# A change to a kernel

A Trainium2 kernel in raw Bass. Each change is traced through the code before it is run; then its result is given, and at the end why.

## The inputs

From the reference program:

~~~python
kernel_name = 'mk_gnn_resnorm_d4_gnn_r16_a645b5'
~~~

The reference program's inputs, by name, type and shape:

~~~text
x: float32 [3125, 64]
src: int32 [100000]
dst: int32 [100000]
edge_attr_4: float32 [100000, 4]
edge_type_9: int32 [100000]
node_vec: float32 [3125]
L0_gnn_Wq: float32 [64, 64]
L0_gnn_bq: float32 [64]
L0_gnn_Wk: float32 [64, 64]
L0_gnn_bk: float32 [64]
L0_gnn_Wv: float32 [64, 64]
L0_gnn_bv: float32 [64]
L0_gnn_Wo: float32 [64, 64]
L0_gnn_bo: float32 [64]
L0_gnn_Wf: float32 [64, 64]
L0_gnn_bf: float32 [64]
L0_gnn_gamma: float32 [64]
L0_gnn_beta: float32 [64]
L1_gnn_W: float32 [64, 64]
L1_gnn_We: float32 [3, 64]
L1_gnn_be: float32 [64]
L1_gnn_Wpre: float32 [192, 64]
L1_gnn_bpre: float32 [64]
L1_gnn_Wpost: float32 [832, 64]
L1_gnn_bpost: float32 [64]
L1_gnn_Wih: float32 [64, 192]
L1_gnn_bih: float32 [192]
L1_gnn_Whh: float32 [64, 192]
L1_gnn_bhh: float32 [192]
L2_gnn_W1a: float32 [64, 128]
L2_gnn_b1a: float32 [128]
L2_gnn_W1b: float32 [128, 128]
L2_gnn_b1b: float32 [128]
L2_gnn_W2a: float32 [128, 128]
L2_gnn_b2a: float32 [128]
L2_gnn_W2b: float32 [128, 128]
L2_gnn_b2b: float32 [128]
L2_gnn_Wlin: float32 [128, 64]
L2_gnn_blin: float32 [64]
L3_gnn_weights: float32 [3, 18, 64, 64]
L3_gnn_biases: float32 [3, 18, 64]
~~~

## The kernel

This version passes the check below. Parts that the changes do not touch are left out, as marked.

~~~python
from contextlib import ExitStack, nullcontext
import concourse.bass as bass
from concourse import mybir
F32 = mybir.dt.float32
BF16 = mybir.dt.bfloat16
I32 = mybir.dt.int32
I16 = mybir.dt.int16
U8 = mybir.dt.uint8
ALU = mybir.AluOpType
ACT = mybir.ActivationFunctionType
X_AXIS = mybir.AxisListType.X
P = 128
N, E, C, R = 3125, 100000, 64, 9
NB = 25
NP = NB * P
NV = N // NB
HEADS, HD = 4, 16
SLOTS = 16
REC = 6
EP, EW = 80, 1250
ROW = 125
NROW = E // ROW
NSTAGE = 2
STEPS = 6400
SP_ = STEPS // P
HI = 25
GW = 512
DIGITS = (0, 3, 8, 11, 16, 19, 22)
BINS = 64
BIG = 1.0e30
EPS = 1e-5
KV = 2 * C + 3
LREC = 8 * SLOTS
GBUF = SLOTS * KV
OWN = 3 * C + 3
GROUPS = [list(range(g, min(g + 4, NB))) for g in range(0, NB, 4)]
PARTS = [(0, 17), (17, 25)]
PAIRS = [list(range(g, min(g + 2, NB))) for g in range(0, NB, 2)]
def build(nc, a, out):
    dram = lambda name, shape, dt=F32: nc.dram_tensor(name, shape, dt, kind="Internal").ap()
# ... lines 41 to 56 left out
    with ExitStack() as ctx:
        sb = lambda name, shape, dt=F32: ctx.enter_context(nc.sbuf_tensor(name, shape, dt))
        sem = lambda name: ctx.enter_context(nc.semaphore(name))
        arena = sb("arena", [P, 26600])
        def at(off, parts, *shape, dt=F32):
            n = 1
            for s in shape:
                n *= s
            v = arena[0:parts, off:off + n]
            if dt != F32:
                v = v.bitcast(dt)
            if len(shape) == 2:
                v = v.rearrange("p (a b) -> p a b", b=shape[1])
            if len(shape) == 3:
                v = v.rearrange("p (a b c) -> p a b c", b=shape[1], c=shape[2])
            return v
# ... lines 73 to 88 left out
        G = [at(0, P, SLOTS, KV), at(GBUF, P, SLOTS, KV)]
# ... lines 90 to 109 left out
        aR = at(20500, P, NB, C)
        mpR = at(22100, P, NB, C)
        sR = at(23700, P, NB, C)
# ... lines 113 to 125 left out
        T1 = sb("T1", [P, NP])
        T2 = sb("T2", [P, NP])
        xN = sb("xN", [P, NB, C])
        x1R = sb("x1R", [P, NB, C])
# ... lines 130 to 169 left out
        ident = sb("ident", [P, P])
# ... lines 171 to 206 left out
        W1 = sb("W1", [C, C])
        Wabm = sb("Wabm", [C + 1, 3 * C])
# ... lines 209 to 211 left out
        edgeB = sb("edgeB", [P, 4, C])
# ... lines 213 to 222 left out
        rowsB = sb("rowsB", [P, 4, C])
        Wrel = sb("Wrel", [C + 1, 2 * R, C])
        tp = ctx.enter_context(nc.psum_tensor("tp", [P, 2, 512], F32))
        mm = ctx.enter_context(nc.psum_tensor("mm", [P, 2, 512], F32))
        l3 = ctx.enter_context(nc.psum_tensor("l3", [P, 3, 512], F32))
        hist = ctx.enter_context(nc.psum_tensor("hist", [P, 512], F32))
# ... lines 229 to 236 left out
        plan_sums, ENDS, BINS_OVER, MAXIMA_T, ROUNDS_OVER = sem("plan_sums"), 1, 2, 3, 4
        info_out, info_in = sem("info_out"), sem("info_in")
        steps_out, steps_in = sem("steps_out"), sem("steps_in")
        tp_full, tp_evac = sem("tp_full"), sem("tp_evac")
        mm_full, mm_evac = sem("mm_full"), sem("mm_evac")
        act_q, act_r = sem("act_q"), sem("act_r")
        stage_out = [sem(f"stage_out{k}") for k in range(NSTAGE)]
        stage_ready, we_spread = sem("stage_ready"), sem("we_spread")
        own_in = sem("own_in")
        x_done, X1, X2, X3 = sem("x_done"), 1, 2, 3
        sums_done, WV, AGG, OUT = sem("sums_done"), 1, 2, 3
        ab_done = sem("ab_done")
        b_out, x2_out, h1_out = sem("b_out"), sem("x2_out"), sem("h1_out")
        z_done = sem("z_done")
        edge_full = sem("edge_full")
        hist_in, hist_oh, hist_mm, hist_done, hist_out = (
            sem(n) for n in ("hist_in", "hist_oh", "hist_mm", "hist_done", "hist_out"))
        cnt_in = sem("cnt_in")
        l3_full, l3_used, final_done, final_out = (sem(n) for n in ("l3_full", "l3_used", "final_done", "final_out"))
        ones_back = sem("ones_back")
# ... lines 257 to 284 left out
        class Gather:
            def __init__(self, name, windows):
                if windows:
                    self.win_ready = sem(name + "_win_ready")
                    self.rec_landed = [sem(f"{name}_rec_landed{u}") for u in range(2)]
                    self.rec_used = sem(name + "_rec_used")
                self.rows_landed = [sem(f"{name}_rows_landed{u}") for u in range(2)]
                self.free = sem(name + "_free")
        LOOP0, LOOP1, LOOP2, LOOP3 = (Gather(f"loop{n}", n != 1) for n in range(4))
        def aligned(engine, begin, end):
            return nc.Fori(begin, end, engines=bass.OrderedEngineSet([engine.engine]),
                           head_slot={engine.engine: 0})
        block = ctx.enter_context(nc.Block())
        NCONST = 13
        NW = 42
        TP_H1 = 8 * len(GROUPS)
        MM_MLP = [1 + k * len(GROUPS) + 3 * len(PAIRS) for k in (3, 5)]
        tmin_small = at(26575, EP, 5, dt=I16)
        dst_next = at(26585, EP, 1, dt=I32)
        descents = at(26586, EP, 2)
        chunk = [at(16250 + 1250 * u, P, EW, dt=I32) for u in range(2)]
        junk_sort = at(18750, P, EW)
        before_m, behind_m, same, same2 = (at(20000 + EP * k, EP, EP) for k in range(4))
        colD, pos_i, ptr_i = (at(20320 + k, EP, 1, dt=I32) for k in range(3))
        colF, ptr_f, rank_f, behind_f, pos_f, next_f, ptr_to = (at(20323 + k, P, 1) for k in range(7))
        recC = at(20330, EP, REC, dt=I32)
        unsorted = sb("unsorted", [P, 1], I32)
        hsrc_q = at(20250, ROW, NROW, dt=I32)
        WMAX = 64 * (NB - 1) + 32 + SLOTS
# ... lines 314 to 326 left out
        S = lambda k: small[:, k, :]
        SI = lambda k: smallI[:, k, :]
        def bc(ap2, n):
            return ap2.unsqueeze(2).to_broadcast([ap2.shape[0], ap2.shape[1], n])
        def bm(ap2, n):
            return ap2.unsqueeze(1).to_broadcast([ap2.shape[0], n, ap2.shape[1]])
        @block.sync
        def _(sp):
# ... lines 335 to 368 left out
            for k, pair in enumerate(PAIRS):
                s, b = k % NSTAGE, slice(pair[0], pair[-1] + 1)
                sp.wait_ge(stage_ready, k + 1)
                dma(kv_rows[:, b, 0:2 * C], stage[:, s, 0:len(pair)]).then_inc(stage_out[s], 16)
            sp.wait_ge(plan_done, RANKS)
            dma(hsrc, a["src"].rearrange("(p n) -> p n", p=ROW)).then_inc(hist_in, 16)
# ... lines 375 to 392 left out
            def lin_rows(i, u):
                return lin_tab[u][bass.ds(i, 1)].rearrange("a p n -> (a p) n")
            def load_index(i, u):
                dma(lin[u][:, 0], lin_rows(i, u)[:, 0:SLOTS]).then_inc(index_in[u], 16)
            def load_attrs(i, u):
                dma(lin[u][:, 1:].rearrange("p k s -> p (k s)"), lin_rows(i, u)[:, SLOTS:]).then_inc(attrs_in[u], 16)
# ... lines 399 to 405 left out
            def load_step(i, u):
                sp.wait_ge(index_used, 2 * i + u + 1)
                load_index(i + 1, u)
                sp.wait_ge(hmin_ready, 2 * i + u + 2)
                load_attrs(i + 1, u)
# ... lines 411 to 430 left out
        def _(pool):
# ... lines 432 to 457 left out
            def gather(dst, table, index):
                return pool.indirect_dma_start(dst, None, table, offs(ap=index, axis=0))
            def scatter(table, index, src, **kw):
                return pool.indirect_dma_start(table, offs(ap=index, axis=0), src, None, **kw)
# ... lines 462 to 524 left out
            with aligned(pool, 0, pairs) as i:
                for u in range(2):
                    word = pool.value_load(stepW[0:1, bass.ds(2 * i + u, 1)], min_val=0, max_val=WMAX)
                    left = word & 31
                    pool.wait_ge(index_in[u], 16 * (i + 1))
                    pool.wait_ge(LOOP1.free, 2 * i + u + 1)
                    pool.sem_inc(pool_steps, 1)
                    for s in range(SLOTS):
                        with (pool.If(left >= s + 1) if s else nullcontext()):
                            gather(G1[u][:, s], b_tab, row_of[u][:, s:s + 1]).then_inc(LOOP1.rows_landed[u], 16)
            pool.wait_ge(x_done, X2)
            big = pool.value_load(totI[0:1, 2:3], min_val=0, max_val=1)
            with pool.If(big > 0):
# ... lines 538 to 540 left out
                gather_loop(LOOP2, G1, x2_tab)
                pool.wait_ge(tp_evac, TP_H1)
                for b in range(NB):
                    scatter(h1_tab, infoR[:, b, 0:1], h1R[:, b]).then_inc(h1_out, 16)
# ... lines 545 to 550 left out
            for b in range(NB):
                pool.wait_ge(final_done, 1 + sum(hi <= b for _, hi in PARTS))
                scatter(out, infoR[:, b, 0:1], sumL3[:, b], bounds_check=N - 1, oob_is_err=False).then_inc(
                    final_out, 16)
            pool.wait_ge(final_out, 16 * NB)
        @block.tensor
        def _(pe):
            ring = {"tp": 0, "mm": 0}
            def transpose_group(aps):
                k = ring["tp"]
                if k >= 2:
                    pe.wait_ge(tp_evac, k - 1)
                for j, ap in enumerate(aps):
                    last = pe.transpose(tp[0:ap.shape[1], k % 2, j * P:(j + 1) * P], ap, ident[:])
                last.then_inc(tp_full, 1)
                ring["tp"] = k + 1
            def transpose_all(src, w=None):
                for g in GROUPS:
                    transpose_group([src(b) for b in g])
                pe.wait_ge(tp_evac, ring["tp"])
            def product_group(parts):
                k = ring["mm"]
                if k >= 2:
                    pe.wait_ge(mm_evac, k - 1)
                for rows, cols, terms in parts:
                    for t, (l, r) in enumerate(terms):
                        last = pe.matmul(mm[0:rows, k % 2, cols[0]:cols[1]], l, r,
                                         start=(t == 0), stop=(t == len(terms) - 1))
                last.then_inc(mm_full, 1)
                ring["mm"] = k + 1
            cols = lambda b: slice(b * P, (b + 1) * P)
# ... lines 582 to 586 left out
            with pe.If(flag > 0):
                with pe.Fori(0, EW) as i:
                    pe.wait_ge(column_ready, i + 1)
                    pe.matmul(l3[:, 2, 0:P], colF.to_broadcast([P, P]), ident[:], start=True, stop=True).then_inc(
                        column_spread, 1)
            pe.wait_ge(consts, NCONST)
            pe.wait_ge(pads_clear, 1)
            pe.wait_ge(x_in, 32)
            transpose_all(lambda b: xN[:, b])
            pe.wait_ge(w_in, 16 * NW)
            for pair in PAIRS:
                product_group([(P, (4 * C * j, 4 * C * (j + 1)), [(T1[0:C + 1, cols(b)], Wkvqf[:])])
                               for j, b in enumerate(pair)])
            pe.wait_ge(edge_full, 1)
            pe.wait_ge(we_spread, 1)
            product_group([(P, (C * j, C * (j + 1)), [(WeB[:, j], Wedge[:])]) for j in range(4)]
                          + [(P, (4 * C, 4 * C + 1), [(ones[0:NV, :], lsum[0:NV, 0:1])]),
                             (3 * SLOTS, (5 * C, 6 * C), [(WeR[:].rearrange("p s k -> p (s k)"), Wedge[:])])])
            pe.wait_ge(plan_done, STARTS)
            pe.matmul(l3[0:P - 1, 1, 0:1], ident[:, 1:P], S(START_)[:, 0:1], start=True, stop=True).then_inc(
                plan_sums, 1)
            pe.wait_ge(plan_done, BINNED)
            pe.matmul(l3[:, 2, 0:BINS], triU[:], own_bin[:], start=True, stop=False)
            pe.matmul(l3[:, 2, 0:BINS], ones[:], reach[:, 1:], start=False, stop=True).then_inc(plan_sums, 1)
            pe.wait_ge(plan_done, MAXIMA)
            pe.transpose(l3[0:NB, 0, 0:P], S(BLKMAX_), ident[:]).then_inc(plan_sums, 1)
            pe.wait_ge(plan_done, ROUNDS)
            pe.matmul(l3[:, 1, 0:NB], bcast[:, 0], triI[:], start=True, stop=True)
            pe.matmul(l3[:, 1, NB:2 * NB], bcast[:, 0], triE[:], start=True, stop=True)
            pe.matmul(l3[:, 1, 2 * NB:3 * NB], bcast[:, 1], ident[0:NB, 0:NB], start=True, stop=True).then_inc(
                plan_sums, 1)
            def clear_counts():
                pe.matmul(l3[:, 0, :], zerosb[:, 0:P], zerosb[:], start=True, stop=True)
            def count_slots(hot):
                for j in range(4):
                    last = pe.matmul(l3[:, 0, :], identB[:], hot[:, j], start=False, stop=True, skip_group_check=True)
                return last
            def transpose_counts(done):
                pe.wait_ge(at_ready, done)
                pe.wait_ge(a_copied, done)
                for c in range(GW // P):
                    last = pe.transpose(tp[:, 0, c * P:(c + 1) * P], packed[:, c * P:(c + 1) * P], ident[:])
                last.then_inc(at_full, 1)
            pe.wait_ge(tp_evac, ring["tp"])
            pe.wait_ge(mm_evac, ring["mm"])
            pe.wait_ge(steps_in, 16)
            pe.wait_ge(oh_ready, 1)
# ... lines 634 to 636 left out
            def count_types(n, g, u):
                pe.wait_ge(hist_oh, g + 2)
                for j in range(8):
                    last = pe.matmul(hist[:, 0:NB * R], oh_lo[:, u, :, j], oh_hi[n][u][:, :, j],
                                     start=False, stop=True, skip_group_check=True)
                last.then_inc(hist_mm, 1)
            pe.drain().then_inc(at_full, 1)
            pairs = pe.value_load(totI[0:1, 0:1], min_val=HI + 1, max_val=STEPS // 2 - 8)
            def step0(i, u, with_hist):
                if True:
                    word = pe.value_load(stepW[0:1, bass.ds(2 * i + u, 1)], min_val=0, max_val=WMAX)
                    new = word & 32
                    pe.wait_ge(ohA_ready, 2 * i + u + 1)
                    count_slots(onehotA).then_inc(ohA_summed, 1)
                    with pe.If(new > 0):
                        pe.wait_ge(a_copied, finished(word))
                        clear_counts()
                    for q in range(3):
                        pe.wait_ge(oh_ready, 6 * i + 3 * u + q + 2)
                        count_slots(onehot[:, (u + q) % 2]).then_inc(oh_summed, 1)
                    with pe.If(new > 0):
                        transpose_counts(finished(word))
                    if with_hist:
                        count_types(0, 2 * i + u, u)
# ... lines 661 to 667 left out
            count_slots(onehotA).then_inc(ohA_summed, 1)
            transpose_counts(NB)
            pe.wait_ge(at_ready, NB + 1)
            pe.wait_ge(sums_done, WV)
            transpose_all(lambda b: sR[:, b])
            pe.wait_ge(ones_back, 1)
            for g in GROUPS:
                product_group([(P, (C * j, C * (j + 1)), [(T1[0:C + 1, cols(b)], Wo[:])])
                               for j, b in enumerate(g)])
            pe.wait_ge(x_done, X1)
            transpose_all(lambda b: x1R[:, b])
            for g in GROUPS:
                product_group([(C, (0, P * len(g)), [(W1[:], T2[0:C, g[0] * P:(g[-1] + 1) * P])])])
            pe.wait_ge(mm_evac, ring["mm"])
            for pair in PAIRS:
                product_group([(P, (4 * C * j, 4 * C * j + 3 * C), [(T1[0:C + 1, cols(b)], Wabm[:])])
                               for j, b in enumerate(pair)])
            def step1(i, u, with_hist):
                pe.wait_ge(attrs_in[u], 16 * (i + 1))
                pe.matmul(tp[0:3 * SLOTS, u, 0:P], eam[u].rearrange("p s k -> p (s k)"), ident[:],
                          start=True, stop=True).then_inc(attrsT_full, 1)
                pe.wait_ge(attrsT_ready, 2 * i + u + 1)
                pe.wait_ge(h_ready, 2 * i + u + 1)
                for j in range(2):
                    last = pe.matmul(mm[:, j, :], eaT[u], Wslots[:, 8 * j:8 * j + 8].rearrange("p s c -> p (s c)"),
                                     start=True, stop=True)
                last.then_inc(edge_terms, 1)
                if with_hist:
                    count_types(1, 2 * i + u + 2 * HI, u)
            pe.wait_ge(mm_evac, ring["mm"])
            pe.wait_ge(w_diag, 1)
            pairs = pe.value_load(totI[0:1, 0:1], min_val=HI + 1, max_val=STEPS // 2 - 8)
# ... lines 700 to 708 left out
            for h in range(2):
                for g in GROUPS:
                    transpose_group([agg[:, b, 2 * h:2 * h + 2].rearrange("p a c -> p (a c)") for b in g])
            pe.wait_ge(tp_evac, ring["tp"])
            for g in GROUPS:
                product_group([(P, (P * j, P * (j + 1)),
# ... lines 715 to 727 left out
            def mlp(Wa, Wb, src, rows):
                transpose_all(src)
                for g in GROUPS:
                    product_group([(P, (0, P * len(g)), [(Wa[:], T1[0:rows, g[0] * P:(g[-1] + 1) * P])])])
                first = ring["mm"] - len(GROUPS)
                for n, g in enumerate(GROUPS):
                    pe.wait_ge(mm_evac, first + n + 1)
                    product_group([(P, (0, P * len(g)), [(Wb[:], T2[:, g[0] * P:(g[-1] + 1) * P])])])
                pe.wait_ge(mm_evac, ring["mm"])
            def conv(c, parts):
                pe.wait_ge(mm_evac, ring["mm"])
                pe.wait_ge(parts_ready, c + 1)
                w = parts.shape[2] * parts.shape[3]
                with pe.Fori(0, 5) as i:
                    for k in range(5):
# ... lines 743 to 748 left out
                        last.then_inc(conv_full, 1)
            pe.wait_ge(x_done, X2)
            big = pe.value_load(totI[0:1, 2:3], min_val=0, max_val=1)
            with pe.If(big < 1):
# ... lines 753 to 760 left out
            for g in GROUPS:
                product_group([(P, (C * j, C * (j + 1)), [(hT[:, cols(b)], Wlin[:])]) for j, b in enumerate(g)])
            pe.wait_ge(x_done, X3)
            transpose_all(lambda b: x1R[:, b])
            for b in range(NB):
# ... lines 766 to 773 left out
        def _(act):
            row = lambda v: v.rearrange("(a n) -> a n", a=1)
            ring = {"tp": 0, "mm": 0, "q": 0}
            def copy_transposed(dst, n, width):
                k = ring["tp"]
                act.wait_ge(tp_full, k + 1)
                act.activation(dst, tp[0:width, k % 2, 0:n], ACT.Copy).then_inc(tp_evac, 1)
                ring["tp"] = k + 1
            def copy_all(dst, width):
                for g in GROUPS:
                    copy_transposed(dst[0:width, g[0] * P:(g[-1] + 1) * P], P * len(g), width)
            def asked():
                act.wait_ge(act_q, ring["q"] + 1)
                ring["q"] += 1
            n = 0
            def w(dst, src):
                nonlocal n
                act.dma_start(dst, src).then_inc(w_in, 16)
                n += 1
# ... lines 793 to 814 left out
                w(t[:], a["L2_gnn_W" + k])
            for j, k in enumerate(("b1a", "b1b", "b2a", "b2b")):
                w(bcol[:, j:j + 1], a["L2_gnn_" + k].rearrange("(n a) -> n a", a=1))
            for j, k in enumerate(("L0_gnn_gamma", "L0_gnn_beta", "L1_gnn_bpre", "L2_gnn_blin")):
                w(rowsB[:, j], row(a[k]).to_broadcast([P, C]))
            w(Wrel[0:C], a["L3_gnn_weights"][2].rearrange("r k n -> k r n"))
            w(Wrel[C:C + 1], a["L3_gnn_biases"][2:3])
            assert n == NW
            copy_all(T1, C)
            act.wait_ge(x_in, 32)
            act.activation(nv[:], nv[:], ACT.Ln, bias=ones[:, 0:1], accum_out=lsum[:, 0:1]).then_inc(edge_full, 1)
            def copy_counts(done):
                act.wait_ge(at_full, done)
                act.activation(packed, l3[:, 0, :], ACT.Copy).then_inc(a_copied, 1)
            def copy_tiles(done):
                act.wait_ge(at_out, 16 * done)
                act.wait_ge(at_full, done + 1)
                act.activation(atS, tp[:, 0, :], ACT.Copy).then_inc(at_ready, 1)
            act.wait_ge(steps_in, 16)
            act.drain().then_inc(at_ready, 1)
            act.drain().then_inc(at_out, 16)
# ... lines 836 to 862 left out
                        copy_tiles(finished(word))
            act.wait_ge(ohA_summed, 2 * pairs + 1)
            copy_counts(NB)
            copy_tiles(NB)
            copy_all(T1, C)
            def std(lo=0, hi=NB):
                asked()
                act.activation(S(STD_)[:, lo:hi], S(VAR_)[:, lo:hi], ACT.Sqrt, bias=epsb[:], scale=1.0 / C).then_inc(
                    act_r, 1)
            std()
            std()
            copy_all(T2, C)
            pairs = act.value_load(totI[0:1, 0:1], min_val=HI + 1, max_val=STEPS // 2 - 8)
            def unpack(i):
                act.wait_ge(pack_split, i + 2)
                act.wait_ge(at_stored, 16 * (i + 1))
                sums = lambda k: edge_sums[:, k, bass.ds(i, 1)]
                act.activation(a_un3[:, 0], digits_of(even_sb)[:, 0:3], ACT.Copy, accum_out=sums(0))
                act.activation(a_un3[:, 1], digits_of(odd_sb)[:, 0:3], ACT.Copy, accum_out=sums(1))
                act.activation(a_un[:, 6 * GW:], digits_of(top_sb)[:, 0], ACT.Copy, accum_out=sums(2))
                act.drain().then_inc(pack_cast, 1)
                act.dma_start(at_tab[bass.ds(i, 1)].rearrange("a p n -> (a p) n"), a_un).then_inc(at_stored, 16)
            def step1(i, u, with_unpack):
                if True:
                    act.wait_ge(attrsT_full, 2 * i + u + 1)
                    act.activation(eaT[u], tp[0:3 * SLOTS, u, 0:P], ACT.Copy).then_inc(attrsT_ready, 1)
                    act.wait_ge(h_ready, 2 * i + u + 2)
                    act.activation(hh[u][:, :, C:2 * C], hh[u][:, :, 0:C], ACT.Square)
                    for dst, bias in ((hmax[u], neg[u]), (hmin[u], pos[u])):
                        for s in range(SLOTS):
                            last = act.activation(dst[:, s], hh[u][:, s, 0:C], ACT.Identity, bias=bias[:, s:s + 1])
                    last.then_inc(hmin_ready, 1)
                if with_unpack:
                    unpack(i)
# ... lines 897 to 912 left out
            asked()
            act.activation(sR, sR, ACT.Tanh).then_inc(act_r, 1)
            std()
            for first in (True, False):
                copy_all(T1, C if first else P)
                for layer in range(2):
                    for g in GROUPS:
                        k = MM_MLP[0 if first else 1] + layer * 7 + g[0] // 4
                        n = P * len(g)
                        act.wait_ge(mm_full, k + 1)
                        act.activation((T2 if layer == 0 else hT)[:, g[0] * P:g[0] * P + n], mm[:, k % 2, 0:n], ACT.Relu,
                                       bias=bcol[:, (0 if first else 2) + layer:(0 if first else 2) + layer + 1]).then_inc(
                                           mm_evac, 1)
                if first:
# ... lines 927 to 943 left out
        def _(dve):
            ring = {"mm": 0, "q": 0, "stage": 0}
            tt, ts, stt, red_ = dve.tensor_tensor, dve.tensor_scalar, dve.scalar_tensor_tensor, dve.tensor_reduce
            d = dve.drain
            def mm_take(fn):
                k = ring["mm"]
                dve.wait_ge(mm_full, k + 1)
                fn(mm[:, k % 2]).then_inc(mm_evac, 1)
                ring["mm"] = k + 1
            def ask(ins):
                ins.then_inc(act_q, 1)
                ring["q"] += 1
                dve.wait_ge(act_r, ring["q"])
# ... lines 957 to 980 left out
            def build_records():
                dve.tensor_copy(rec_sb[:, :, 0], src_sb)
                dve.tensor_copy(rec_sb[:, :, 5], typ_sb)
                dve.tensor_copy(rec_sb[:, :, 1:5], attr_sb.bitcast(I32))
                d()
# ... lines 986 to 1009 left out
                def load_column(i):
                    dve.tensor_copy(colD, dst_sb[:, bass.ds(i, 1)])
                    dve.tensor_copy(colF[0:EP], dst_sb[:, bass.ds(i, 1)])
                    dve.tensor_copy(recC.unsqueeze(1), rec_sb[:, bass.ds(i, 1), :])
                    d().then_inc(column_ready, 1)
# ... lines 1015 to 1062 left out
            for pair in PAIRS:
# ... lines 1064 to 1067 left out
                k = ring["mm"]
                dve.wait_ge(mm_full, k + 1)
                bank = mm[:, k % 2].rearrange("p (b c) -> p b c", c=4 * C)[:, 0:n]
                dve.tensor_copy(stage[:, s, 0:n], bank[:, :, 0:2 * C]).then_inc(stage_ready, 1)
                dve.tensor_copy(ownN[:, pair[0]:pair[-1] + 1, 0:2 * C], bank[:, :, 2 * C:]).then_inc(mm_evac, 1)
                ring["mm"] = k + 1
                ring["stage"] += 1
            dve.wait_ge(mm_full, ring["mm"] + 1)
            dve.tensor_copy(edgeB[:].rearrange("p a c -> p (a c)"), mm[:, ring["mm"] % 2, 0:4 * C])
            dve.tensor_copy(Wslots[:], bm(mm[0:3 * SLOTS, ring["mm"] % 2, 5 * C:6 * C], SLOTS)).then_inc(w_spread, 1)
            ts(lsum[:, 1:2], mm[:, ring["mm"] % 2, 4 * C:4 * C + 1], 1.0 / N, None, op0=ALU.mult).then_inc(mm_evac, 1)
            ring["mm"] += 1
            dve.tensor_copy(ownN[:, :, 2 * C:3 * C], xN[:])
            cmp_row = junk_dve[:, 0:NB * ROW].rearrange("p (b n) -> p b n", n=ROW)
            for g in range(0, NB, 5):
                dve.wait_ge(row_in[g // 5], 16 * 5)
                tt(cmp_row[:, g:g + 5], dstrow[:, g:g + 5], bc(nodeF[:, g:g + 5], ROW), ALU.is_lt)
                d()
                red_(S(CNT_)[:, g:g + 5], cmp_row[:, g:g + 5], X_AXIS, ALU.add)
            d()
            stt(out=S(START_), in0=S(K_), scalar=float(ROW), in1=S(CNT_), op0=ALU.mult, op1=ALU.add).then_inc(plan_done, 1)
# ... lines 1089 to 1245 left out
            def load_word(reg, g):
                w = dve.value_load(stepW[0:1, bass.ds(g, 1)], min_val=0, max_val=WMAX)
                dve.reg_mov(reg, dve.snap(w))
            def expect_rows(u):
                left = dve.snap(word[u]) & 31
                dve.reg_add(landed[u], landed[u], dve.snap(left * 16))
            def wait_rows(L, u):
                dve.wait_ge(L.rows_landed[u], dve.snap(landed[u]))
            def prepare_step(g, u):
                load_word(ahead[u], g + 2)
                expect_rows(u)
            def end_step(u):
                dve.reg_mov(before, word[u])
                dve.reg_mov(word[u], ahead[u])
            def begin_loop(L, windows=True):
                dve.reg_mov(before, 0)
                for u in range(2):
                    dve.reg_mov(landed[u], 0)
                    load_word(word[u], u)
                    if windows:
                        next_window(L, u, block_in(word[u]))
                prepare_step(0, 0)
                if windows:
                    d().then_inc(L.rec_used, 1)
                d().then_inc(L.free, 2)
            def next_window(L, u, blk):
                p_ = small[:, PTR_, bass.ds(blk, 1)]
                ts(win[u][:], p_, float(E), None, op0=ALU.min)
                d()
                tt(p_, p_, small[:, PER_, bass.ds(blk, 1)], ALU.add)
                d().then_inc(L.win_ready, 1)
            def step_head(L, i, u):
                blk = block_in(word[u])
                dve.wait_ge(L.rec_landed[u], 16 * (i + 1))
                next_window(L, u, block_in(ahead[u]))
                r_ = small[:, REM_, bass.ds(blk, 1)]
                stt(out=masks[u], in0=slotF[:], scalar=r_, in1=slotOK[:, bass.ds(blk, 1), :].rearrange("p a s -> p (a s)"),
                    op0=ALU.is_lt, op1=ALU.mult)
                d()
                tt(r_, r_, small[:, PER_, bass.ds(blk, 1)], ALU.subtract)
                return blk
            def reset_loop():
                dve.tensor_copy(S(PTR_), infoR[:, :, 1])
                dve.tensor_copy(S(REM_), S(DEGR_))
# ... lines 1290 to 1300 left out
            def type_hots(n, g, t, u):
                dve.wait_ge(hist_mm, g + 1)
                cols = bass.ds(t, 8)
                tt(oh_lo[:, u], lane_of[n], bm(partB[:, cols], P), ALU.is_equal)
                tt(oh_hi[n][u], code_of[n], bm(codeB[:, cols], NB * R), ALU.is_equal).then_inc(hist_oh, 1)
            def step0(i, u, with_hist):
                blk = step_head(LOOP0, i, u)
                wait_rows(LOOP0, u)
                q_ = ownR[:, bass.ds(blk, 1), 0:C].to_broadcast([P, SLOTS, C])
                tt(prod[:, :, 0:C], G[u][:, :, 0:C], q_, ALU.mult)
                prepare_step(2 * i + u + 1, 1 - u)
                d()
                red_(score[u][:], prod[:, :, 0:C].rearrange("p s (h c) -> p s h c", h=HEADS), X_AXIS, ALU.add)
                d()
                ts(score[u][:], score[u][:], -40.0, 40.0, op0=ALU.max, op1=ALU.min).then_inc(score_ready, 1)
                tt(digit[u], G[u][:, :, 2 * C + 1], masks[u], ALU.mult)
                dve.wait_ge(lin_out[u], 16 * (i + 1))
                ea = rec[u][:].bitcast(F32)
                dve.tensor_copy(row_of[u], G[u][:, :, 2 * C + 2])
                tt(ewm[u], ea[:, :, 4], masks[u], ALU.mult)
                stt(out=relation[u], in0=rec[u][:, :, 5], scalar=1.0, in1=masks[u], op0=ALU.add, op1=ALU.mult)
                ts(neg[u], masks[u], 1.0, BIG, op0=ALU.subtract, op1=ALU.mult)
                ts(pos[u], masks[u], 1.0, -BIG, op0=ALU.subtract, op1=ALU.mult)
                ts(negcode[u], G[u][:, SLOTS - 4:, 2 * C], -1.0, None, op0=ALU.mult)
                d()
                ts(negdigit[u], digit[u][:, SLOTS - 4:], -1.0, None, op0=ALU.mult).then_inc(ohA_operands, 1)
                tt(eam[u], ea[:, :, 1:4], bc(ewm[u], 3), ALU.mult).then_inc(LOOP0.rec_used, 1)
                d().then_inc(lin_ready, 1)
                for q in range(3):
                    dve.wait_ge(oh_summed, 6 * i + 3 * u + q + 1)
                    for j in range(4):
                        s = 4 * q + j
                        last = ts(onehot[:, (u + q) % 2, j], colI, G[u][:, s, 2 * C:2 * C + 1], digit[u][:, s:s + 1],
                                  op0=ALU.is_equal, op1=ALU.mult)
                    last.then_inc(oh_ready, 1)
                if with_hist:
                    type_hots(0, 2 * i + u, 8 * (2 * i + u), u)
                dve.wait_ge(exp_ready, 2 * i + u + 1)
                e_ = weighted[u][:, :, C:C + HEADS]
                tt(e_, expd[u][:], bc(masks[u], HEADS), ALU.mult)
                d()
                tt(weighted[u][:, :, 0:C].rearrange("p s (h c) -> p s h c", h=HEADS),
                   G[u][:, :, C:2 * C].rearrange("p s (h c) -> p s h c", h=HEADS),
                   e_.unsqueeze(3).to_broadcast([P, SLOTS, HEADS, HD]), ALU.mult)
                end_step(u)
                d().then_inc(LOOP0.free, 1)
                red_(red[:, 0:C + HEADS], weighted[u].rearrange("p s c -> p c s"), X_AXIS, ALU.add)
                d()
                v_ = accV[:, bass.ds(blk, 1), :]
                tt(v_, v_, red[:, 0:C + HEADS].unsqueeze(1), ALU.add)
                d()
            pairs = dve.value_load(totI[0:1, 0:1], min_val=HI + 1, max_val=STEPS // 2 - 8)
            with aligned(dve, 0, HI) as i:
                for u in range(2):
                    step0(i, u, True)
            with aligned(dve, HI, pairs) as i:
                for u in range(2):
                    step0(i, u, False)
            dve.wait_ge(LOOP0.rec_landed[0], 16 * (pairs + 1))
            dve.wait_ge(at_full, NB + 1)
            dve.wait_ge(at_out, 16 * (NB + 1))
            flat3 = lambda ap: ap.rearrange("p b c -> p (b c)")
            scr = prod.rearrange("p s c -> p (s c)")[:, 0:NB * C].rearrange("p (b c) -> p b c", c=C)
            def layernorm(dst, src, lo=0, hi=NB):
                dst, src, tmp = dst[:, lo:hi], src[:, lo:hi], scr[:, lo:hi]
                mu, var, std = (S(k)[:, lo:hi] for k in (MU_, VAR_, STD_))
                red_(mu, src, X_AXIS, ALU.add)
                d()
                ts(mu, mu, 1.0 / C, None, op0=ALU.mult)
                d()
                tt(src, src, bc(mu, C), ALU.subtract)
                d()
                tt(tmp, src, src, ALU.mult)
                d()
                red_(var, tmp, X_AXIS, ALU.add)
                ask(d())
                dve.reciprocal(std, std)
                d()
                tt(dst, src, bc(std, C), ALU.mult)
                d()
            zp = small[:, ZP_:ZP_ + 4, :].rearrange("p a b -> p (a b)").rearrange("p (b h) -> p b h", h=HEADS)
            ts(zp, accV[:, :, C:], 1.0, None, op0=ALU.add)
            d()
            dve.reciprocal(zp, zp)
            d()
            tt(sR.rearrange("p b (h c) -> p b h c", h=HEADS), accV[:, :, 0:C].rearrange("p b (h c) -> p b h c", h=HEADS),
               zp.unsqueeze(3).to_broadcast([P, NB, HEADS, HD]), ALU.mult).then_inc(sums_done, 1)
            dve.memset(T1[C:C + 1], 1.0)
            dve.memset(T2[C:C + 1], 1.0).then_inc(ones_back, 1)
            own = lambda k: ownR[:, :, k * C:(k + 1) * C]
            for g in GROUPS:
                n = len(g)
                mm_take(lambda bank: tt(own(1)[:, g[0]:g[-1] + 1], own(1)[:, g[0]:g[-1] + 1],
                                        bank[:, 0:C * n].rearrange("p (b c) -> p b c", c=C), ALU.add))
            d()
            dve.tensor_copy(x1R[:], own(1))
            d()
            layernorm(x1R[:], x1R[:])
            tt(x1R[:], x1R[:], bm(rowsB[:, 0], NB), ALU.mult)
            d()
            tt(x1R[:], x1R[:], bm(rowsB[:, 1], NB), ALU.add)
            d()
            tt(x1R[:], x1R[:], own(1), ALU.add)
            d()
            tt(x1R[:], x1R[:], own(2), ALU.add)
            d()
            layernorm(x1R[:], x1R[:])
            d().then_inc(x_done, 1)
            for g in GROUPS:
                n = P * len(g)
                mm_take(lambda bank: dve.tensor_copy(T1[0:C, g[0] * P:g[0] * P + n], bank[0:C, 0:n]))
            for pair in PAIRS:
                k = ring["mm"]
                dve.wait_ge(mm_full, k + 1)
                s = slice(pair[0], pair[-1] + 1)
                v = mm[:, k % 2].rearrange("p (b c) -> p b c", c=4 * C)[:, 0:len(pair)]
                tt(aR[:, s], v[:, :, 0:C], bm(edgeB[:, 0], len(pair)), ALU.add)
                dve.tensor_copy(sR[:, s], v[:, :, C:2 * C]).then_inc(ab_done, 1)
                dve.tensor_copy(mpR[:, s], v[:, :, 2 * C:3 * C]).then_inc(mm_evac, 1)
                ring["mm"] += 1
            dve.memset(accMx, -BIG)
            dve.memset(accMn, BIG)
            dve.memset(accS, 0.0)
            dve.tensor_copy(lane_of[1], bc(laneI[0:ROW], 8))
            dve.tensor_copy(code_of[1], bc(codeI[0:ROW], 8))
            begin_loop(LOOP1, windows=False)
            dve.memset(hmax[1], -BIG)
            dve.memset(hmin[1], BIG)
            dve.memset(hh[1], 0.0)
            d().then_inc(hmin_ready, 1)
            d().then_inc(pack_split, 1)
            d().then_inc(pack_cast, 1)
            d().then_inc(at_stored, 16)
            d().then_inc(h_ready, 1)
            def add_step(g, u):
                blk = block_in(before)
                parts = ((hh[u], accS, ALU.add, red[:, 0:2 * C]), (hmax[u], accMx, ALU.max, red[:, 2 * C:3 * C]),
                         (hmin[u], accMn, ALU.min, red[:, 3 * C:4 * C]))
                dve.wait_ge(hmin_ready, g + 1)
                for t, acc, op, r in parts:
                    red_(r, t.rearrange("p s c -> p c s"), X_AXIS, op)
                d()
                for t, acc, op, r in parts:
                    v_ = acc[:, bass.ds(blk, 1), :]
                    tt(v_, v_, r.unsqueeze(1), op)
                d()
            def step1(i, u, with_hist):
                blk = block_in(word[u])
                h = hh[u][:, :, 0:C]
                wait_rows(LOOP1, u)
                tt(h, G1[u], aR[:, bass.ds(blk, 1), :].to_broadcast([P, SLOTS, C]), ALU.add).then_inc(index_used, 1)
                dve.wait_ge(attrs_in[u], 16 * (i + 1))
                prepare_step(2 * i + u + 1, 1 - u)
                d().then_inc(LOOP1.free, 1)
                tt(h, h, bc(ewm[u], C), ALU.mult)
                tt(rel_hot[:], bc(relation[u], R), bm(relF[:], SLOTS), ALU.is_equal)
                d()
                red_(rel_sum[:], rel_hot[:].rearrange("p s r -> p r s"), X_AXIS, ALU.add)
                d()
                v_ = accT[:, bass.ds(blk, 1), :]
                tt(v_, v_, rel_sum[:].unsqueeze(1), ALU.add)
                dve.wait_ge(edge_terms, 2 * i + u + 1)
                tt(h, h, mm[:].rearrange("p a (s c) -> p (a s) c", c=C), ALU.add).then_inc(h_ready, 1)
                if with_hist:
                    type_hots(1, 2 * i + u + 2 * HI, 8 * (2 * i + u) + 16 * HI, u)
                if with_hist and u == 0:
                    dve.wait_ge(pack_in, 16 * (i + 1))
                    dve.wait_ge(pack_cast, i + 1)
                    ts(even_sb, pack_sb, 0x070707, None, op0=ALU.bitwise_and)
                    ts(odd_sb, pack_sb, 3, 0x071F1F, op0=ALU.logical_shift_right, op1=ALU.bitwise_and)
                    ts(top_sb, pack_sb[:, 0:P], 22, 3, op0=ALU.logical_shift_right, op1=ALU.bitwise_and)
                    d().then_inc(pack_split, 1)
                add_step(2 * i + u, 1 - u)
                end_step(u)
# ... lines 1475 to 1642 left out
INPUTS = ["x", "src", "dst", "edge_attr_4", "edge_type_9", "node_vec",
# ... lines 1644 to 1647 left out
def kernel(**inputs):
# ... lines 1649 to 1654 left out
    for name in INPUTS:
        v = np.ascontiguousarray(inputs[name])
        arrays["in_" + name] = v
        args[name] = nc.dram_tensor("in_" + name, v.shape, mb.dt.from_np(v.dtype), kind="ExternalInput").ap()
    out = nc.dram_tensor("out_0", (N, C), mb.dt.float32, kind="ExternalOutput").ap()
# ... lines 1660 to 1663 left out
~~~

## The check

Each version is built for the chip and then run in the instruction-level simulator with its race detector on. The run must end, and the outputs must be finite and agree with the reference within bounds. A version can fail by a data race, a semaphore race, a deadlock, NaN or inf, wrong values, a read of memory that it has not written, or a refusal by the build. The simulator fills memory that was never written with NaN and refuses most reads of bytes that still belong to an earlier tile. The race detector takes semaphore waits and drains, with what follows from them, as order. Queue order serves between TensorE's matmuls and transposes, except in the row-tile case below; on another engine it does not order a compute instruction's write after an earlier compute instruction's read, whatever the distance. It also counts as data races, when nothing orders them, two engines on one PSUM bank and 32-partition quadrant, reads included; two matmuls from different row tiles of one tiling mode into one bank and quadrant; and two Pool instructions in which different Q7 cores both read or both write the same 16 partitions, the cores being counted from each operand's start partition. A wait on an engine's compute instruction covers its earlier compute instructions. Most reads of SBUF or PSUM bytes last written under another tensor's name are refused, padding included.

## Change 1, to the kernel above

~~~diff
--- before.py
+++ after.py
@@ -243,7 +243,7 @@
         stage_out = [sem(f"stage_out{k}") for k in range(NSTAGE)]
         stage_ready, we_spread = sem("stage_ready"), sem("we_spread")
         own_in = sem("own_in")
-        x_done, X1, X2, X3 = sem("x_done"), 1, 2, 3
+        x_done, X1A, X1, X2, X3 = sem("x_done"), 1, 2, 3, 4
         sums_done, WV, AGG, OUT = sem("sums_done"), 1, 2, 3
         ab_done = sem("ab_done")
         b_out, x2_out, h1_out = sem("b_out"), sem("x2_out"), sem("h1_out")
@@ -297,8 +297,10 @@
         block = ctx.enter_context(nc.Block())
         NCONST = 13
         NW = 42
-        TP_H1 = 8 * len(GROUPS)
-        MM_MLP = [1 + k * len(GROUPS) + 3 * len(PAIRS) for k in (3, 5)]
+        TP_H1 = 8 * len(GROUPS) + 1
+        HALVES = [GROUPS[0:3], GROUPS[3:]]
+        W1T = T2[0:C, 1100:1100 + C]
+        MM_MLP = [2 + k * len(GROUPS) + 3 * len(PAIRS) for k in (2, 4)]
         tmin_small = at(26575, EP, 5, dt=I16)
         dst_next = at(26585, EP, 1, dt=I32)
         descents = at(26586, EP, 2)
@@ -597,11 +599,17 @@
             for pair in PAIRS:
                 product_group([(P, (4 * C * j, 4 * C * (j + 1)), [(T1[0:C + 1, cols(b)], Wkvqf[:])])
                                for j, b in enumerate(pair)])
+            k = ring["tp"]
+            pe.wait_ge(tp_evac, k - 1)
+            pe.transpose(tp[0:C, k % 2, 0:C], W1[:], ident[0:C, 0:C]).then_inc(tp_full, 1)
+            ring["tp"] = k + 1
             pe.wait_ge(edge_full, 1)
             pe.wait_ge(we_spread, 1)
             product_group([(P, (C * j, C * (j + 1)), [(WeB[:, j], Wedge[:])]) for j in range(4)]
                           + [(P, (4 * C, 4 * C + 1), [(ones[0:NV, :], lsum[0:NV, 0:1])]),
                              (3 * SLOTS, (5 * C, 6 * C), [(WeR[:].rearrange("p s k -> p (s k)"), Wedge[:])])])
+            pe.wait_ge(tp_evac, ring["tp"])
+            product_group([(C, (0, 3 * C), [(W1T, Wabm[0:C])])])
             pe.wait_ge(plan_done, STARTS)
             pe.matmul(l3[0:P - 1, 1, 0:1], ident[:, 1:P], S(START_)[:, 0:1], start=True, stop=True).then_inc(
                 plan_sums, 1)
@@ -674,14 +682,15 @@
             for g in GROUPS:
                 product_group([(P, (C * j, C * (j + 1)), [(T1[0:C + 1, cols(b)], Wo[:])])
                                for j, b in enumerate(g)])
-            pe.wait_ge(x_done, X1)
-            transpose_all(lambda b: x1R[:, b])
-            for g in GROUPS:
-                product_group([(C, (0, P * len(g)), [(W1[:], T2[0:C, g[0] * P:(g[-1] + 1) * P])])])
-            pe.wait_ge(mm_evac, ring["mm"])
-            for pair in PAIRS:
-                product_group([(P, (4 * C * j, 4 * C * j + 3 * C), [(T1[0:C + 1, cols(b)], Wabm[:])])
-                               for j, b in enumerate(pair)])
+            for half, done in zip(HALVES, (X1A, X1)):
+                pe.wait_ge(x_done, done)
+                for g in half:
+                    transpose_group([x1R[:, b] for b in g])
+                pe.wait_ge(tp_evac, ring["tp"])
+                for pair in PAIRS:
+                    if half[0][0] <= pair[0] <= half[-1][-1]:
+                        product_group([(P, (4 * C * j, 4 * C * j + 3 * C), [(T2[0:C + 1, cols(b)], Wabm[:])])
+                                       for j, b in enumerate(pair)])
             def step1(i, u, with_hist):
                 pe.wait_ge(attrs_in[u], 16 * (i + 1))
                 pe.matmul(tp[0:3 * SLOTS, u, 0:P], eam[u].rearrange("p s k -> p (s k)"), ident[:],
@@ -821,8 +830,12 @@
             w(Wrel[C:C + 1], a["L3_gnn_biases"][2:3])
             assert n == NW
             copy_all(T1, C)
+            copy_transposed(W1T, C, C)
             act.wait_ge(x_in, 32)
             act.activation(nv[:], nv[:], ACT.Ln, bias=ones[:, 0:1], accum_out=lsum[:, 0:1]).then_inc(edge_full, 1)
+            k = 1 + len(PAIRS)
+            act.wait_ge(mm_full, k + 1)
+            act.activation(Wabm[0:C], mm[0:C, k % 2, 0:3 * C], ACT.Copy).then_inc(mm_evac, 1)
             def copy_counts(done):
                 act.wait_ge(at_full, done)
                 act.activation(packed, l3[:, 0, :], ACT.Copy).then_inc(a_copied, 1)
@@ -869,9 +882,31 @@
                 asked()
                 act.activation(S(STD_)[:, lo:hi], S(VAR_)[:, lo:hi], ACT.Sqrt, bias=epsb[:], scale=1.0 / C).then_inc(
                     act_r, 1)
-            std()
-            std()
-            copy_all(T2, C)
+            def take_pair(k):
+                pair = PAIRS[k]
+                bank = 2 + len(PAIRS) + len(GROUPS) + k
+                s = slice(pair[0], pair[-1] + 1)
+                v = mm[:, bank % 2].rearrange("p (b c) -> p b c", c=4 * C)[:, 0:len(pair)]
+                act.wait_ge(mm_full, bank + 1)
+                act.activation(sR[:, s], v[:, :, C:2 * C], ACT.Copy).then_inc(ab_done, 1)
+                act.activation(aR[:, s], v[:, :, 0:C], ACT.Copy)
+                act.activation(mpR[:, s], v[:, :, 2 * C:3 * C], ACT.Copy).then_inc(mm_evac, 1)
+            def copy_half(half):
+                for g in half:
+                    copy_transposed(T2[0:C, g[0] * P:(g[-1] + 1) * P], P * len(g), C)
+            first, second = ((half[0][0], half[-1][-1] + 1) for half in HALVES)
+            std(*first)
+            std(*first)
+            copy_half(HALVES[0])
+            for k in range(4):
+                take_pair(k)
+            std(*second)
+            for k in range(4, 6):
+                take_pair(k)
+            std(*second)
+            copy_half(HALVES[1])
+            for k in range(6, len(PAIRS)):
+                take_pair(k)
             pairs = act.value_load(totI[0:1, 0:1], min_val=HI + 1, max_val=STEPS // 2 - 8)
             def unpack(i):
                 act.wait_ge(pack_split, i + 2)
@@ -1074,9 +1109,10 @@
                 ring["stage"] += 1
             dve.wait_ge(mm_full, ring["mm"] + 1)
             dve.tensor_copy(edgeB[:].rearrange("p a c -> p (a c)"), mm[:, ring["mm"] % 2, 0:4 * C])
+            dve.tensor_copy(Wabm[C:C + 1, 0:C], mm[C:C + 1, ring["mm"] % 2, 0:C])
             dve.tensor_copy(Wslots[:], bm(mm[0:3 * SLOTS, ring["mm"] % 2, 5 * C:6 * C], SLOTS)).then_inc(w_spread, 1)
             ts(lsum[:, 1:2], mm[:, ring["mm"] % 2, 4 * C:4 * C + 1], 1.0 / N, None, op0=ALU.mult).then_inc(mm_evac, 1)
-            ring["mm"] += 1
+            ring["mm"] += 2
             dve.tensor_copy(ownN[:, :, 2 * C:3 * C], xN[:])
             cmp_row = junk_dve[:, 0:NB * ROW].rearrange("p (b n) -> p b n", n=ROW)
             for g in range(0, NB, 5):
@@ -1357,6 +1393,7 @@
                 for u in range(2):
                     step0(i, u, False)
             dve.wait_ge(LOOP0.rec_landed[0], 16 * (pairs + 1))
+            dve.memset(T2[C:C + 1], 1.0)
             dve.wait_ge(at_full, NB + 1)
             dve.wait_ge(at_out, 16 * (NB + 1))
             flat3 = lambda ap: ap.rearrange("p b c -> p (b c)")
@@ -1385,45 +1422,37 @@
             d()
             tt(sR.rearrange("p b (h c) -> p b h c", h=HEADS), accV[:, :, 0:C].rearrange("p b (h c) -> p b h c", h=HEADS),
                zp.unsqueeze(3).to_broadcast([P, NB, HEADS, HD]), ALU.mult).then_inc(sums_done, 1)
-            dve.memset(T1[C:C + 1], 1.0)
-            dve.memset(T2[C:C + 1], 1.0).then_inc(ones_back, 1)
+            dve.memset(T1[C:C + 1], 1.0).then_inc(ones_back, 1)
             own = lambda k: ownR[:, :, k * C:(k + 1) * C]
-            for g in GROUPS:
-                n = len(g)
-                mm_take(lambda bank: tt(own(1)[:, g[0]:g[-1] + 1], own(1)[:, g[0]:g[-1] + 1],
-                                        bank[:, 0:C * n].rearrange("p (b c) -> p b c", c=C), ALU.add))
-            d()
-            dve.tensor_copy(x1R[:], own(1))
-            d()
-            layernorm(x1R[:], x1R[:])
-            tt(x1R[:], x1R[:], bm(rowsB[:, 0], NB), ALU.mult)
-            d()
-            tt(x1R[:], x1R[:], bm(rowsB[:, 1], NB), ALU.add)
-            d()
-            tt(x1R[:], x1R[:], own(1), ALU.add)
-            d()
-            tt(x1R[:], x1R[:], own(2), ALU.add)
-            d()
-            layernorm(x1R[:], x1R[:])
-            d().then_inc(x_done, 1)
-            for g in GROUPS:
-                n = P * len(g)
-                mm_take(lambda bank: dve.tensor_copy(T1[0:C, g[0] * P:g[0] * P + n], bank[0:C, 0:n]))
-            for pair in PAIRS:
-                k = ring["mm"]
-                dve.wait_ge(mm_full, k + 1)
-                s = slice(pair[0], pair[-1] + 1)
-                v = mm[:, k % 2].rearrange("p (b c) -> p b c", c=4 * C)[:, 0:len(pair)]
-                tt(aR[:, s], v[:, :, 0:C], bm(edgeB[:, 0], len(pair)), ALU.add)
-                dve.tensor_copy(sR[:, s], v[:, :, C:2 * C]).then_inc(ab_done, 1)
-                dve.tensor_copy(mpR[:, s], v[:, :, 2 * C:3 * C]).then_inc(mm_evac, 1)
-                ring["mm"] += 1
+            for half, done in zip(HALVES, (X1A, X1)):
+                lo, hi = half[0][0], half[-1][-1] + 1
+                w = slice(lo, hi)
+                for g in half:
+                    n = len(g)
+                    mm_take(lambda bank: tt(own(1)[:, g[0]:g[-1] + 1], own(1)[:, g[0]:g[-1] + 1],
+                                            bank[:, 0:C * n].rearrange("p (b c) -> p b c", c=C), ALU.add))
+                d()
+                dve.tensor_copy(x1R[:, w], own(1)[:, w])
+                d()
+                layernorm(x1R[:], x1R[:], lo, hi)
+                tt(x1R[:, w], x1R[:, w], bm(rowsB[:, 0], hi - lo), ALU.mult)
+                d()
+                tt(x1R[:, w], x1R[:, w], bm(rowsB[:, 1], hi - lo), ALU.add)
+                d()
+                tt(x1R[:, w], x1R[:, w], own(1)[:, w], ALU.add)
+                d()
+                tt(x1R[:, w], x1R[:, w], own(2)[:, w], ALU.add)
+                d()
+                layernorm(x1R[:], x1R[:], lo, hi)
+                d().then_inc(x_done, 1)
+            ring["mm"] += len(PAIRS)
+            begin_loop(LOOP1, windows=False)
             dve.memset(accMx, -BIG)
             dve.memset(accMn, BIG)
             dve.memset(accS, 0.0)
             dve.tensor_copy(lane_of[1], bc(laneI[0:ROW], 8))
             dve.tensor_copy(code_of[1], bc(codeI[0:ROW], 8))
-            begin_loop(LOOP1, windows=False)
+            dve.wait_ge(mm_evac, ring["mm"])
             dve.memset(hmax[1], -BIG)
             dve.memset(hmin[1], BIG)
             dve.memset(hh[1], 0.0)
~~~

### Trace

1. The diff, hunk by hunk.
 - `x_done` gains X1A=1, so X1=2, X2=3, X3=4.
 - TP_H1 goes from 56 to 57. HALVES is defined. W1T is a view of T2, columns 1100:1164. MM_MLP changes.
 - PE adds a transpose of W1 into `tp` and a product W1T × `Wabm[0:C]` into `mm`.
 - PE splits the x1 transposes and Wabm products by half, reads T2 and drops the W1 products with their `pe.wait_ge(mm_evac, ring["mm"])`.
 - ACT copies W1T and rewrites `Wabm[0:C]`.
 - ACT takes the 13 pairs through `take_pair` and runs four ranged `std` calls.
 - DVE writes `Wabm[C:C+1, 0:C]` and adds 2 to its ring.
 - DVE clears T2's ones row earlier and runs the layernorms by half.
 - DVE moves `begin_loop` and the accumulator clears ahead of a new wait on `mm_evac`.

2. `mm` ring counts. Pairs are groups 0..12, edge is 13 and the fold is 14, so the ring is 15; DVE's 13+2 agrees. ACT computes k=14 and waits `mm_full` 15. The Wo groups are 15..21. `take_pair` uses 2+13+7+k = 22+k, up to 34, and the ring ends at 35. The old ring ended at 13+1+7+7+13=41, a shift of −6. MM_MLP goes from 61, 75 to 55, 69, the same shift, and the parity is kept.

3. `tp` ring. The W1 transpose is group 7 on bank 1 and waits `tp_evac` 6, which covers group 5, the previous user of that bank. ACT's ring counts it through `copy_transposed`. One extra group makes TP_H1 57.

4. Is the fold the right algebra? The old path gave (x1·W1)·Wabm. `pe.transpose` gives W1ᵀ, and a matmul with lhsT=W1ᵀ computes W1·Wabm, [64,192]. ACT stores that after `mm_full` 15, so PE's read of the old rows is finished. Row C receives row 64 of the edge product, which replaces the addition of `edgeB[:, 0]`. Whether the old row C was zero in those columns is in left-out lines. The write precedes DVE's edge `mm_evac`, and PE later waits for 15.

5. Can the edge evacuation (DVE) and the fold evacuation (ACT) be confused? Group 14 waits for 13, and ACT cannot increment before group 14 exists, so only DVE's first 13 count. The next `mm_evac` wait is `pe.wait_ge(mm_evac, ring["mm"])` at 15, which needs both. It holds.

6. Does early ACT work block? ACT now waits `tp_full` 8 before Ln. PE reaches that transpose after the pairs, which do not need `edge_full`. ACT then waits for group 14, which needs `tp_evac` 8, already given by the W1T copy. No cycle appears in the printed lines.

7. Halves. HALVES[0] is blocks 0..11, HALVES[1] is 12..24. Pairs 0..5 have first blocks 0..10 and go with the first half; 6..12 go with the second. ACT takes 0..3, runs a `std`, takes 4..5, runs a `std`, copies the half, takes 6..12. DVE's asks come in the order first, first, second, second, matching ACT.

8. Deadlock check for the Wo groups. PE issues groups 15..21 before it waits X1A. Group 20 waits `mm_evac` 19, which includes DVE's take of group 18. DVE makes that take after the first half's layernorms, which need only ACT's two `std(*first)`. DVE then increments X1A and goes on to 18..21, so PE gets through.

9. The handover of `mm_evac` from DVE to ACT. The question is whether each PE wait names one set of increments. The old code changed writers only by DVE's own order here. Now groups 18..21 belong to DVE's second half, and X1A is incremented before any of them is taken. After issuing group 21 (bank 1), PE finds X1A met, transposes three groups and waits only for `tp_evac`, which ACT gives.
 - Product 22 (bank 0) waits `mm_evac` 21. ACT has nothing of the pairs yet, so this means groups 0..20. It is sound.
 - Product 22 completes, `mm_full` is 23, and ACT's `take_pair(0)` ends with `.then_inc(mm_evac, 1)`.
 - Product 23 (bank 1) waits `mm_evac` 22. The twenty-second increment may be DVE's for group 21 or ACT's for group 22.

10. Does anything order DVE's take of group 21 before ACT's increment for group 22? ACT waits on `act_q` for the first half, on `tp_full`, and on `mm_full` 23. None of these depends on DVE having read group 21. ACT's `std(*second)` would, but it comes after `take_pair(3)`. PE's wait for X1 would too, but it comes after pairs 0..5. The two increments are therefore unordered and the value 22 can be met by either.

11. Consequence. If ACT's increment arrives first, product 23 writes bank 1 while DVE's add of group 21 still reads it. The PSUM page of the Trainium skill counts a TensorE write against a VectorE read of one bank and quadrant as a collision. In likely timing DVE is far ahead, with transposes and copies in between, so the values would come out right; but the wait itself is ambiguous on every schedule. The same ambiguity repeats at `mm_evac` 23 for product 24.

12. Remaining places.
 - `ab_done` still gets 13 increments, each on the sR copy.
 - T2's ones row is written by DVE before X1A, hence before PE's read.
 - DVE's early clears of `accMx`, `accMn`, `accS`, the moved T2 memset and W1T's place in T2 depend on layouts in left-out lines; the printed code does not decide them.
 - The new `dve.wait_ge(mm_evac, ring["mm"])` asks for 35, the full total, and is unambiguous.

13. Weighing. The counts, the algebra and the deadlock question all close. The fault that remains is the wait of product 23 on `mm_evac` 22, which DVE's increment for group 21 or ACT's for group 22 can meet. A bank race follows from it only on an unusual schedule, so the semaphore race ranks first. The forecast is a semaphore race.

Verdict before the run: it fails with a semaphore race (chance of passing: 18 in 100).

### Result

The version failed with a semaphore race.

~~~text
SemaphoreRace: Activation (I-4215) increments semaphore 125:mm_evac from 22 to 23 and is not ordered after PE (I-2829)'s wait for it >= 22, which can be met by DVE (I-6253) (incremented it to 22) and also by this update: on hardware the wait may pass after either.
~~~

## Trying a fix

Steps 9 and 10 found this fault. PE's wait for `mm_evac` >= 22 before product 23 can be met by DVE's take of group 21 or by ACT's `take_pair(0)`. The repair tried here holds back product 22, and with it ACT's increment, until DVE's take is counted.

~~~diff
--- before.py
+++ after.py
@@ -683,4 +683,5 @@
                 product_group([(P, (C * j, C * (j + 1)), [(T1[0:C + 1, cols(b)], Wo[:])])
                                for j, b in enumerate(g)])
+            pe.wait_ge(mm_evac, ring["mm"])
             for half, done in zip(HALVES, (X1A, X1)):
                 pe.wait_ge(x_done, done)
~~~

The new wait asks for 22 before any pair product exists, so only the first 22 takes meet it; ACT's next increment follows `mm_full` 23 and hence the wait. DVE reaches group 21's take without any pair product, so no deadlock arises. The totals stay at 35. The risk is a hidden fault: ACT's early writes to `aR`, `sR`, `mpR` and T2, or DVE's moved clears, may overlap tiles placed in left-out lines. Chance of passing: 77 in 100.

The patched version passed the check.

The run confirms that counting all 22 takes before product 22 removes the semaphore race and causes no deadlock; the patched version was not run on a chip. The patch cures the fault. It gives up the overlap of the first half's transposes with DVE's takes of groups 20 and 21; the takes of 18 and 19 come before those transposes in any case, since product 21 waits for `mm_evac` 20. The same wait placed after the transposes, before the half's first product, would keep the overlap; that placement was not run. The forecast's doubt about layouts was a guess at left-out lines.

## Why change 1 failed

The deciding rule is the one behind the message: an update that can also meet a wait is a race when it is ordered neither after the wait nor after the increments that the wait counted. ACT's update for group 22 is ordered neither after PE's wait for 22 nor after DVE's increment for group 21.

The passing kernel had DVE alone evacuate the Wo, W1 and pair groups, in its own order, and a full `mm_evac` wait stood before the pairs.

On a chip, an early ACT increment lets product 23 write bank 1 while DVE may still read group 21. Such a schedule was not run.

The trace in hindsight. The forecast was right, and steps 9 and 10 decided it.

Two statements are false. Step 9, "The old code changed writers only by DVE's own order here": no evacuating engine changed there, since DVE evacuated all 7 Wo, 7 W1 and 13 pair groups. Step 1, "DVE clears T2's ones row earlier": the moved `dve.memset(T2[C:C + 1], 1.0)` sets that row to one.

The recounts hold: ring 15 after the fold, 22 after Wo, 35 after the pairs, MM_MLP 55 and 69, TP_H1 57.

The patched version's pass bears out in the simulator what steps 4 and 12 left open, Wabm's old row and the layouts in left-out lines. Step 11's repeat at 23 is closed by the same added wait.

To carry over. When the evacuation of a shared ring moves from one engine to another, check at the handover whether the new engine can increment the shared semaphore before the old engine's last increment, because waits for k - 1 then no longer say who has finished.
